# Segment sums handled in pairs through both halves of the G bank, with a longer message ring, z sharing h1's buffer, and a shifted node schedule

A Trainium2 kernel in raw Bass, reviewed for correctness before it was run.

## The reference

~~~python
import numpy as np
import jax
import jax.numpy as jnp
def _softmax(x, axis=-1):
    return jax.nn.softmax(x, axis=axis)
def _gelu(x):
    return jax.nn.gelu(x, approximate=True)
def _silu(x):
    return jax.nn.silu(x)
def _sigmoid(x):
    return jax.nn.sigmoid(x)
def _layernorm(x, axis=-1, eps=1e-05):
    m = jnp.mean(x, axis=axis, keepdims=True)
    v = jnp.var(x, axis=axis, keepdims=True)
    return (x - m) / jnp.sqrt(v + eps)
def _scatter_add(tgt, idx, src, axis=0):
    return tgt.at[idx].add(src)
def _segment_sum(src, seg, n):
    return jax.ops.segment_sum(src, seg, n)
kernel_name = 'mk_gnn_resnorm_d1_gnn_r8_62d724'
def setup_inputs(seed: int=0):
    np.random.seed(seed)
    _w = jnp.asarray
    def _rec_inputs():
        import jax
        import jax.numpy as jnp
        _gk = jax.random.key(seed)
        x = -0.0003929 + 0.9999 * jax.random.normal(jax.random.fold_in(_gk, 1), (8192, 256), jnp.float32)
        src = jax.random.randint(jax.random.fold_in(_gk, 2), (131072,), 0, 8192, jnp.int32)
        dst = jax.random.randint(jax.random.fold_in(_gk, 3), (131072,), 0, 8192, jnp.int32)
        _o = jnp.argsort(dst, stable=True)
        src = src[_o]
        dst = dst[_o]
        edge_attr_64 = 8.74812e-05 + 1.00005 * jax.random.normal(jax.random.fold_in(_gk, 12), (131072, 64), jnp.float32)
        return (x, src, dst, edge_attr_64)
    x, src, dst, edge_attr_64 = _rec_inputs()
    def _L0_gnn_setup():
        import math
        import jax, jax.numpy as jnp
        import numpy as np
        N, C, E, ED, B, H = (8192, 256, 131072, 64, 256, 4)
        NPG = N // B
        BN_EPS = 1e-05
        def _bn(h, gamma, beta):
            return h * (gamma / jnp.sqrt(1.0 + BN_EPS)) + beta
        key = jax.random.key(seed)
        ks = jax.random.split(key, 16)
        g = lambda k, shape, fan: (jax.random.normal(k, shape) / np.sqrt(fan)).astype(jnp.float32)
        x = jax.random.normal(ks[0], (N, C), dtype=jnp.float32)
        edge_index = jax.random.randint(ks[1], (2, E), 0, N)
        edge_attr = jax.random.normal(ks[2], (E, ED), dtype=jnp.float32)
        batch = jnp.repeat(jnp.arange(B), NPG)
        return {'x': x, 'edge_attr': edge_attr, 'w_e': g(ks[3], (ED, C), ED), 'b_e': jnp.zeros((C,), jnp.float32), 'w1': g(ks[4], (C, C), C), 'b1': jnp.zeros((C,), jnp.float32), 'w2': g(ks[5], (C, C), C), 'b2': jnp.zeros((C,), jnp.float32), 'bn1_g': jnp.ones((C,), jnp.float32), 'bn1_b': jnp.zeros((C,), jnp.float32), 'in_w': g(ks[6], (3 * C, C), C), 'in_b': jnp.zeros((3 * C,), jnp.float32), 'out_w': g(ks[7], (C, C), C), 'out_b': jnp.zeros((C,), jnp.float32), 'bn2_g': jnp.ones((C,), jnp.float32), 'bn2_b': jnp.zeros((C,), jnp.float32), 'm_w1': g(ks[8], (C, 2 * C), C), 'm_b1': jnp.zeros((2 * C,), jnp.float32), 'm_w2': g(ks[9], (2 * C, C), 2 * C), 'm_b2': jnp.zeros((C,), jnp.float32), 'bn3_g': jnp.ones((C,), jnp.float32), 'bn3_b': jnp.zeros((C,), jnp.float32), 'edge_index': edge_index, 'batch': batch}
    _L0_gnn_all = _L0_gnn_setup()
    _L0_gnn_in = {k: v for k, v in _L0_gnn_all.items() if k in ('w_e', 'b_e', 'w1', 'b1', 'w2', 'b2', 'bn1_g', 'bn1_b', 'in_w', 'in_b', 'out_w', 'out_b', 'bn2_g', 'bn2_b', 'm_w1', 'm_b1', 'm_w2', 'm_b2', 'bn3_g', 'bn3_b')}
    del _L0_gnn_all
    return {'x': x, 'src': src, 'dst': dst, 'edge_attr_64': edge_attr_64, 'L0_gnn_w_e': _L0_gnn_in['w_e'], 'L0_gnn_b_e': _L0_gnn_in['b_e'], 'L0_gnn_w1': _L0_gnn_in['w1'], 'L0_gnn_b1': _L0_gnn_in['b1'], 'L0_gnn_w2': _L0_gnn_in['w2'], 'L0_gnn_b2': _L0_gnn_in['b2'], 'L0_gnn_bn1_g': _L0_gnn_in['bn1_g'], 'L0_gnn_bn1_b': _L0_gnn_in['bn1_b'], 'L0_gnn_in_w': _L0_gnn_in['in_w'], 'L0_gnn_in_b': _L0_gnn_in['in_b'], 'L0_gnn_out_w': _L0_gnn_in['out_w'], 'L0_gnn_out_b': _L0_gnn_in['out_b'], 'L0_gnn_bn2_g': _L0_gnn_in['bn2_g'], 'L0_gnn_bn2_b': _L0_gnn_in['bn2_b'], 'L0_gnn_m_w1': _L0_gnn_in['m_w1'], 'L0_gnn_m_b1': _L0_gnn_in['m_b1'], 'L0_gnn_m_w2': _L0_gnn_in['m_w2'], 'L0_gnn_m_b2': _L0_gnn_in['m_b2'], 'L0_gnn_bn3_g': _L0_gnn_in['bn3_g'], 'L0_gnn_bn3_b': _L0_gnn_in['bn3_b']}
def reference(x, src, dst, edge_attr_64, L0_gnn_w_e, L0_gnn_b_e, L0_gnn_w1, L0_gnn_b1, L0_gnn_w2, L0_gnn_b2, L0_gnn_bn1_g, L0_gnn_bn1_b, L0_gnn_in_w, L0_gnn_in_b, L0_gnn_out_w, L0_gnn_out_b, L0_gnn_bn2_g, L0_gnn_bn2_b, L0_gnn_m_w1, L0_gnn_m_b1, L0_gnn_m_w2, L0_gnn_m_b2, L0_gnn_bn3_g, L0_gnn_bn3_b):
    import jax
    import jax.numpy as jnp
    def _L0_gnn_ref(x, edge_attr, w_e, b_e, w1, b1, w2, b2, bn1_g, bn1_b, in_w, in_b, out_w, out_b, bn2_g, bn2_b, m_w1, m_b1, m_w2, m_b2, bn3_g, bn3_b, edge_index, batch):
        import math
        import jax, jax.numpy as jnp
        import numpy as np
        N, C, E, ED, B, H = (8192, 256, 131072, 64, 256, 4)
        NPG = N // B
        BN_EPS = 1e-05
        def _bn(h, gamma, beta):
            return h * (gamma / jnp.sqrt(1.0 + BN_EPS)) + beta
        src, dst = (edge_index[0], edge_index[1])
        ea = edge_attr @ w_e + b_e
        msg = jax.nn.relu(x[src] + ea)
        agg = jax.ops.segment_sum(msg, dst, num_segments=N)
        t = x + agg
        h_local = jax.nn.relu(t @ w1 + b1) @ w2 + b2
        h_local = _bn(h_local + x, bn1_g, bn1_b)
        hd = x.reshape(B, NPG, C)
        qkv = hd @ in_w.T + in_b
        q, k, v = jnp.split(qkv, 3, axis=-1)
        dh = C // H
        rs = lambda a: a.reshape(B, NPG, H, dh).transpose(0, 2, 1, 3)
        q, k, v = (rs(q), rs(k), rs(v))
        scores = jnp.einsum('bhqd,bhkd->bhqk', q, k) / np.sqrt(dh)
        attn = jax.nn.softmax(scores, axis=-1)
        o = jnp.einsum('bhqk,bhkd->bhqd', attn, v).transpose(0, 2, 1, 3).reshape(B, NPG, C)
        h_attn = (o @ out_w.T + out_b).reshape(N, C)
        h_attn = _bn(h_attn + x, bn2_g, bn2_b)
        out = h_local + h_attn
        out = out + (jax.nn.relu(out @ m_w1 + m_b1) @ m_w2 + m_b2)
        return _bn(out, bn3_g, bn3_b)
    edge_index = jnp.stack([src, dst])
    batch0 = jnp.zeros((8192,), jnp.int32)
    x = _layernorm(x + _L0_gnn_ref(x, edge_attr_64, L0_gnn_w_e, L0_gnn_b_e, L0_gnn_w1, L0_gnn_b1, L0_gnn_w2, L0_gnn_b2, L0_gnn_bn1_g, L0_gnn_bn1_b, L0_gnn_in_w, L0_gnn_in_b, L0_gnn_out_w, L0_gnn_out_b, L0_gnn_bn2_g, L0_gnn_bn2_b, L0_gnn_m_w1, L0_gnn_m_b1, L0_gnn_m_w2, L0_gnn_m_b2, L0_gnn_bn3_g, L0_gnn_bn3_b, edge_index, batch0), axis=-1)
    return x
_drawn_inputs = setup_inputs
def setup_inputs(seed=0):
    import zlib
    import numpy as np
    out = dict(_drawn_inputs(seed))
    spreads = {'L0_gnn_b_e': (0.0, 0.1),
     'L0_gnn_b1': (0.0, 0.724),
     'L0_gnn_b2': (0.0, 0.568),
     'L0_gnn_bn1_g': (1.0, 0.2),
     'L0_gnn_bn1_b': (0.0, 0.624),
     'L0_gnn_in_b': (0.0, 0.464),
     'L0_gnn_out_b': (0.0, 0.577),
     'L0_gnn_bn2_g': (1.0, 0.554),
     'L0_gnn_bn2_b': (0.0, 0.637),
     'L0_gnn_m_b1': (0.0, 0.8),
     'L0_gnn_m_b2': (0.0, 0.697),
     'L0_gnn_bn3_g': (1.0, 0.2),
     'L0_gnn_bn3_b': (0.0, 0.8)}
    factors = {}
    for name, (base, spread) in spreads.items():
        noise = np.random.default_rng([zlib.crc32(name.encode()), seed]).standard_normal(out[name].shape)
        drawn = base * np.exp(spread * noise) if base else spread * noise
        out[name] = jnp.asarray(drawn.astype(out[name].dtype))
    for name, factor in factors.items():
        out[name] = (out[name] * factor).astype(out[name].dtype)
    return out
~~~

## The kernel before

This version passed the check below.

Parts that the change does not touch are left out, as marked.

~~~python
from contextlib import ExitStack
import concourse.bass as bass
from concourse import mybir
fp32 = mybir.dt.float32
i32 = mybir.dt.int32
ALU = mybir.AluOpType
ACT = mybir.ActivationFunctionType
AX = mybir.AxisListType
N, C, E, ED = 8192, 256, 131072, 64
H, NPG = 4, 32
DH = C // H
CC = C // 128
P = 128
TG = 8
GE = TG * P
NG = E // GE
PG = TG // 2
NP = NG * PG
IT = 32
GI = NG // IT
TI = GI * PG // 2
ND = NP // 2
NB = N // IT
NX = 8
NM = 8
NEA = 3
AHEAD = 3
SLACK = 1
BN_SCALE = 1.0 / (1.0 + 1e-5) ** 0.5
LN_EPS = 1e-5
PER = N // NG
SUB = 2
TS = TG // SUB
W = P // SUB
FULL = 512
NJ = N // FULL
RB = FULL // P
V_INB, V_B1, V_B2, V_G1, V_A1, V_OB, V_G2, V_A2, V_MB1, V_MB2, V_G3, V_A3 = (
    0, 6, 8, 10, 12, 14, 16, 18, 20, 24, 26, 28)
NV = 30
NXT, NOT = 3, 2
SCALE_TURN, FOLD_TURN, BIAS_TURN = 9, 11, 12
HEADS = {"q": (0, 1), "k": (2, 3), "sc": (4, 5, 7, 8), "soft": (6, 9), "v": (10, 11),
         "av": (13, 15)}
HEADS_EARLY = {"q": (0, 1), "k": (2, 3), "sc": (4, 5, 6, 7), "soft": (6, 8), "v": (8, 9),
               "av": (10, 11)}
def heads_base(J):
    return max(16 * J - 12, 12 * J)
BLOCKS = [(FULL * J, FULL) for J in range(12)] + [
    (6144 + 256 * n, 256) for n in range(6)] + [(7680 + 128 * n, 128) for n in range(4)]
NODES = {"w1": (0, 1), "B": (3, 5), "z": (4, 6), "m1": (7, 8, 9, 10), "m2": (11, 13),
         "T": (14, 15), "log": (15, 16), "y": (16, 17), "xn": (8, 9), "out": (17, 18)}
NODES_256 = {"w1": (0,), "B": (1,), "z": (2,), "m1": (2, 3), "m2": (4,), "T": (5,), "log": (6,),
             "y": (7,), "xn": (2,), "out": (8,)}
FIRST_256 = {12: 213, 13: 219, 14: 225, 15: 231, 16: 237, 17: 245}
NODES_128 = {
    18: {"w1": (249,), "B": (250,), "z": (251,), "m1": (251,), "m2": (252,), "T": (253,),
         "log": (254,), "y": (255,), "xn": (249,), "out": (256,)},
    19: {"w1": (252,), "B": (253,), "z": (254,), "m1": (254,), "m2": (255,), "T": (256,),
         "log": (257,), "y": (258,), "xn": (), "out": (259,)},
    20: {"w1": (256,), "B": (257,), "z": (258,), "m1": (258,), "m2": (259,), "T": (260,),
         "log": (261,), "y": (262,), "xn": (254,), "out": (263,)},
    21: {"w1": (257,), "B": (258,), "z": (259,), "m1": (259,), "m2": (260,), "T": (261,),
         "log": (261,), "y": (262,), "xn": (), "out": (263,)},
}
LASTB = 21
SUMS = {(2 * n + 3 if n < NG - 4 else 2 * n + 2): n for n in range(NG)}
TURNS = 264
CHUNKS = {"w1": CC, "B": CC, "m1": 2 * CC, "m2": CC}
def uses(b, stage):
    w = BLOCKS[b][1]
    if stage == "T":
        return max(1, w // 256)
    return max(1, CHUNKS[stage] * w // FULL)
def before(b, stage):
    return sum(uses(n, stage) for n in range(b))
def chunks(b, stage, use):
    w = BLOCKS[b][1]
    per = CHUNKS[stage] // uses(b, stage)
    return [(per * use + n, slice(n * w, (n + 1) * w)) for n in range(per)]
def nodes_in(turn, stages):
    found = []
    for b in range(len(BLOCKS)):
        if b < 12:
            plan, base = NODES, 16 * b + 21
        elif b < 18:
            plan, base = NODES_256, FIRST_256[b]
        else:
            plan, base = NODES_128[b], 0
        found += [(b, s, n) for s in stages for n, at in enumerate(plan[s]) if base + at == turn]
    return found
def heads_in(turn, stages):
    found = []
    for J in range(NJ):
        plan = HEADS_EARLY if J < 3 else HEADS
        found += [(J, s, n) for s in stages for n, at in enumerate(plan[s])
                  if heads_base(J) + at == turn]
    return found
def covering(first, last):
    return max(b for b, (n0, w) in enumerate(BLOCKS) if n0 < last and n0 + w > first)
def stores_before(unit):
    return sum(2 if 256 * u >= 7680 else 1 for u in range(unit % 2, unit, 2))
class Kept:
    pass
def gnn_layer(nc, t, out):
    k = Kept()
    k.t, k.out = t, out
    k.sum_dram = nc.dram_tensor("sum_dram", (N, C), fp32, kind="Internal").ap()
    k.oT_dram = nc.dram_tensor("oT_dram", (IT, P, CC, NB), fp32, kind="Internal").ap()
    with ExitStack() as ctx:
        def sb(name, shape, dt=fp32):
            return ctx.enter_context(nc.sbuf_tensor(name, shape, dt))
        k.bank = [ctx.enter_context(nc.psum_tensor(f"bank{n}", [P, 512], fp32)) for n in range(8)]
        k.EA, k.G = k.bank[0:4], k.bank[4]
        k.X = k.bank[5:8]
        k.XA, k.XN, k.KB = k.X
        k.aggT = sb("aggT", [P, CC, N])
        k.ident, k.iota = sb("ident", [P, P]), sb("iota", [P, W])
        k.even, k.eps = sb("even", [P, 1]), sb("eps", [P, 1])
        k.vecT = sb("vecT", [P, NV])
# ... lines 121 to 124 left out
        k.lohi = sb("lohi", [P, 6, SUB])
        k.bad = sb("bad", [P, 1])
        k.srcs = sb("srcs", [P, NG * TG], i32)
        k.rel = sb("rel", [P, NG, TG])
        k.we = sb("we", [P, C])
        k.iwT, k.owT = sb("iwT", [P, CC, 3 * C]), sb("owT", [P, CC, C])
        k.w1, k.w2 = sb("w1", [P, CC, C]), sb("w2", [P, CC, C])
        k.m1, k.m2 = sb("m1", [P, CC, 2 * C]), sb("m2", [P, 4, C])
        k.xg = sb("xg", [P, NX, 2 * C])
        k.ea = sb("ea", [P, NEA, 4 * P])
        k.msg = sb("msg", [P, NM, 2 * C])
        k.onehot = sb("onehot", [P, 2, TG, W])
        k.agg = sb("agg", [P, C])
        k.be_rows = k.agg
        k.xT = sb("xT", [P, NXT, CC, FULL])
        k.qT = sb("qT", [P, CC, FULL])
        k.kbd = sb("kbd", [P, CC, RB, 2, P])
        k.vn = k.qT[:, :, :].rearrange("p c (a n) -> p (c a) n", n=C)
        k.dif, k.probT = sb("dif", [P, RB, H, NPG]), sb("probT", [P, 2, 2 * H, P])
        k.ex = k.prob = k.dif
        k.mx, k.sm, k.rs = sb("mx", [P, H]), sb("sm", [P, 2 * H]), sb("rs", [P, 2 * H])
        k.oT = sb("oT", [P, NOT, CC, FULL])
        k.h1, k.o = sb("h1", [P, CC, FULL]), sb("o", [P, CC, FULL])
        k.z, k.h2 = sb("z", [P, CC, FULL]), sb("h2", [P, 4, FULL])
        k.xn = sb("xn", [P, 2, 2, C])
        k.y = k.xn
        k.dst_g = k.h2[:, 0:2, :].rearrange("p c n -> p (c n)").bitcast(i32)
        k.dst_p = k.oT[:, 0, :, :].rearrange("p c (g t) -> p (c g) t", t=TG).bitcast(i32)
        k.gammas = k.xn[:, :, :, :].rearrange("p a b c -> p (a b) c")[:, 0:3, :]
        k.stats, k.mv = sb("stats", [P, 2, 2, 6]), sb("mv", [P, 2, 2, 2])
        k.logv, k.root = sb("logv", [P, 2, 2]), sb("root", [P, 2, 2])
        k.rstd, k.fix = sb("rstd", [P, 2]), sb("fix", [P, 2])
        program(nc, k)
def program(nc, k):
    t, EA, G, KB = k.t, k.EA, k.G, k.KB
    aggT, ident, vecT, s12 = k.aggT, k.ident, k.vecT, k.s12
    xg, ea, msg, onehot = k.xg, k.ea, k.msg, k.onehot
    with ExitStack() as ctx:
        def sem(name):
            return ctx.enter_context(nc.semaphore(name))
        s_src, s_src2, s_dstg, s_dstp = (sem(f"s_{n}_loaded") for n in (
            "src", "src_rest", "dst_groups", "dst_tiles"))
        s_we, s_vec, s_in, s_ow, s_w1, s_w2, s_m1, s_m2, s_gam = (
            sem(f"s_{n}_loaded") for n in ("we", "vectors", "in_w", "out_w", "w1", "w2",
                                           "m1", "m2", "gammas"))
        s_ber, s_kbd = sem("s_be_rows_loaded"), sem("s_kbd_cleared")
        s_ident, s_set, s_own = sem("s_ident"), sem("s_banks_set"), sem("s_setup_chain")
# ... lines 172 to 216 left out
        def _(sp):
# ... lines 218 to 221 left out
            def load_xT(J):
                if J >= NXT:
                    last = covering((J - NXT) * FULL, (J - NXT + 1) * FULL)
                    sp.wait_ge(s_o, before(last + 1, "B"))
                for two in range(2):
                    sp.dma_start(k.xT[:, J % NXT, :, two * NB:(two + 1) * NB],
# ... lines 228 to 242 left out
            for turn in range(TURNS):
# ... lines 244 to 257 left out
                for b, stage, use in nodes_in(turn, ("out", "xn")):
                    unit, sub = rows(b, use)
                    if stage == "out":
                        row = BLOCKS[b][0] + use * 256
                        count = (sub.stop - sub.start) * P
                        sp.wait_ge(s_y, before(b, "T") + use + 1)
                        sp.dma_start(k.out[row:row + count, :].rearrange("(b p) c -> p b c", p=P),
                                     k.y[:, unit % 2, sub, :]).then_inc(s_out[unit % 2], 16)
                    else:
                        if unit < 2:
# ... lines 268 to 283 left out
        def _(pool):
            nc.gpsimd.memset(ident[:, :], 0.0).then_inc(s_ident, 1)
            pool.wait_ge(s_ident, 1)
            nc.gpsimd.affine_select(out=ident[:, :], in_=ident[:, :], compare_op=ALU.not_equal,
# ... lines 288 to 293 left out
            for q in range(NP):
                if q == 0:
                    pool.wait_ge(s_src, 16)
                if q == 8 * PG:
                    pool.wait_ge(s_src2, 16)
                if q >= NX and q % 2 == 0:
                    pool.wait_ge(s_seed, q - NX + 2)
                for n in range(2):
                    at = 2 * q + n
                    pool.indirect_dma_start(
                        xg[:, q % NX, n * C:(n + 1) * C], None,
                        t["x"],
                        bass.IndirectOffsetOnAxis(k.srcs[:, at:at + 1], 0)
                    ).then_inc(s_xg[q % NX], 16)
            with pool.If(pool.value_load(k.bad_i[0:1, 0:1], min_val=0, max_val=1) > 0):
# ... lines 309 to 311 left out
        def _(act):
            nc.scalar.preload_act_table_set("natural_log_exp_and_others")
            act.dma_start(k.be_rows[:, :], t["be_rows"]).then_inc(s_ber, 16)
            act.dma_start(k.we[:, :], t["we"]).then_inc(s_we, 16)
            act.dma_start(vecT[:, :], t["vec"]).then_inc(s_vec, 16)
            act.dma_start(k.iwT[:, :, :], t["in_w"]).then_inc(s_in, 16)
            act.dma_start(k.gammas[:, :, :], t["gammas"]).then_inc(s_gam, 16)
            act.dma_start(k.owT[:, :, :], t["out_w"]).then_inc(s_ow, 16)
            act.dma_start(k.w1[:, :, :], t["w1"]).then_inc(s_w1, 16)
            act.dma_start(k.w2[:, :, :], t["w2"]).then_inc(s_w2, 16)
            act.dma_start(k.m1[:, :, :], t["m1"]).then_inc(s_m1, 16)
            act.dma_start(k.m2[:, :, :], t["m2"]).then_inc(s_m2, 16)
            def message(q):
                act.wait_ge(s_prod, q // 2 + 1)
                nc.scalar.activation(msg[:, q % NM, :], EA[q % 4][:, :], ACT.Relu
                                     ).then_inc(s_msg, 1)
            def copy_agg(n):
                act.wait_ge(s_seg, n + 1)
                nc.scalar.copy(k.agg[:, :], G[:, 0:C]).then_inc(s_agg, 1)
            def attention(J, stage, n):
                X = k.XA
                if stage == "q":
                    if J == 0 and n == 0:
                        act.wait_ge(s_vec, 16)
                    act.wait_ge(s_qk, 4 * J + n + 1)
                    nc.scalar.activation(k.qT[:, n, :], X[:, :], ACT.Identity,
                                         bias=vecT[:, V_INB + n:V_INB + n + 1]).then_inc(s_qkc, 1)
                if stage == "k":
                    if J == 0 and n == 0:
                        act.wait_ge(s_kbd, 1)
                    act.wait_ge(s_qk, 4 * J + 2 + n + 1)
                    for h in range(2):
                        of = slice(h * DH, (h + 1) * DH)
                        ins = nc.scalar.activation(
                            k.kbd[of, n, :, h, :], X[of, :].rearrange("p (r n) -> p r n", n=P),
                            ACT.Identity, bias=vecT[of, V_INB + 2 + n:V_INB + 3 + n])
                    ins.then_inc(s_qkc, 1)
                if stage == "soft":
# ... lines 350 to 353 left out
                if stage == "v":
                    act.wait_ge(s_v, 2 * J + n + 1)
                    nc.scalar.copy(k.vn[:, 2 * n:2 * n + 2, :].rearrange("p b c -> p (b c)"),
                                   X[:, :]).then_inc(s_vc, 1)
                if stage == "av":
                    act.wait_ge(s_av, 2 * J + n + 1)
                    if J >= NOT and n == 0:
                        act.wait_ge(s_ost[J % NOT], 32 * (J // NOT))
                    nc.scalar.copy(k.oT[:, J % NOT, :, n * NB:(n + 1) * NB],
                                   X[:, :].rearrange("p (c n) -> p c n", c=CC)).then_inc(s_oc, 1)
            def node(b, stage, use):
                at = cols(b)
                if stage == "w1":
                    act.wait_ge(s_p1, before(b, "w1") + use + 1)
                    for c, of in chunks(b, "w1", use):
                        ins = nc.scalar.activation(k.h1[:, c, at], bank(b, "w1")[:, of], ACT.Relu,
                                                   bias=vecT[:, V_B1 + c:V_B1 + c + 1])
                    ins.then_inc(s_h1, 1)
                if stage == "z":
                    act.wait_ge(s_o, before(b, "B") + use + 1)
                    if b == 0 and use == 0:
                        act.wait_ge(s_bias, 1)
                    for c, _ in chunks(b, "B", use):
                        ins = nc.scalar.activation(k.z[:, c, at], k.o[:, c, at], ACT.Identity,
                                                   bias=k.c3[:, c:c + 1], scale=s12[:, 4 + c:5 + c])
                    ins.then_inc(s_z, 1)
                if stage == "m1":
                    act.wait_ge(s_p3, before(b, "m1") + use + 1)
                    for c, of in chunks(b, "m1", use):
                        ins = nc.scalar.activation(k.h2[:, c, at], bank(b, "m1")[:, of], ACT.Relu,
                                                   bias=k.mb1[:, c:c + 1])
                    ins.then_inc(s_h2, 1)
                if stage == "log":
                    v = before(b, "T") + use
                    _, sub = rows(b, use)
                    act.wait_ge(s_mv, v + 1)
                    nc.scalar.activation(k.logv[:, v % 2, sub], k.mv[:, v % 2, sub, 1], ACT.Ln,
                                         bias=k.eps[:, 0:1]).then_inc(s_log, 1)
                    act.wait_ge(s_log, v + 1)
                    nc.scalar.activation(k.root[:, v % 2, sub], k.logv[:, v % 2, sub], ACT.Exp,
                                         scale=-0.5).then_inc(s_root, 1)
            for turn in range(TURNS):
                for q in (2 * turn, 2 * turn + 1):
                    if q < NP:
                        message(q)
                if turn in SUMS:
                    copy_agg(SUMS[turn])
                for J, stage, n in heads_in(turn, ("q", "k", "soft", "v", "av")):
                    attention(J, stage, n)
                for b, stage, use in nodes_in(turn, ("z", "w1", "m1", "log")):
                    node(b, stage, use)
            with act.If(act.value_load(k.bad_i[0:1, 0:1], min_val=0, max_val=1) > 0):
                act.wait_ge(s_go, 1)
                general_scalar(nc, k, g, act)
        @block.vector
        def _(dve):
            made, soft = [0], [0]
            def step_of(ins):
# ... lines 412 to 415 left out
            def soft_of(ins):
                ins.then_inc(s_soft, 1)
                soft[0] += 1
            lo, hi, base, bad, span, off = (k.lohi[:, n, :] for n in range(6))
            even = k.even[:, 0:1].to_broadcast([P, SUB])
            X = k.XN
# ... lines 422 to 424 left out
            dve.wait_ge(s_ber, 16)
            step_of(nc.vector.tensor_copy(KB[:, 0:C], k.be_rows[:, :]))
            dve.wait_ge(s_dstg, 16)
            by_sub = k.dst_g[:, :].rearrange("p (s e) -> p s e", s=SUB)
# ... lines 429 to 526 left out
            def add_agg(n):
                at = [nc.vector.value_load(k.base_i[0:1, sub, n:n + 1], min_val=0, max_val=N - W)
                      for sub in range(SUB)]
                dve.wait_ge(s_aggT, n + 1)
                if n:
                    dve.wait_ge(s_added, n)
                if n == 0:
                    for m in range(AHEAD - 1):
                        dve.wait_ge(s_pre[m], 16)
                block = n // GI + AHEAD - 1
                if n % GI == 0 and block < IT:
                    dve.wait_ge(s_pre[block % 2], 16 * (block // 2 + 1))
                sums = G[:, 0:C].rearrange("p (c n) -> p c n", n=P)
                for sub in range(SUB):
                    if sub:
                        dve.wait_ge(s_half, n + 1)
                    window = aggT[:, :, bass.ds(at[sub], W)]
                    nc.vector.tensor_tensor(window, sums[:, :, sub * W:(sub + 1) * W], window,
                                            ALU.add).then_inc(s_added if sub else s_half, 1)
            def attention(J, stage, n):
                quarter = [slice(m * NPG, (m + 1) * NPG) for m in range(P // NPG)]
                scores = k.XA[:, :].rearrange("p (h n) -> p h n", n=P)
                if stage == "sc":
                    dve.wait_ge(s_sc, 4 * J + n + 1)
                    for g in quarter:
# ... lines 552 to 575 left out
            def node(b, stage, use):
                at = cols(b)
                J, of_slab = part(b)
                if stage == "B":
                    dve.wait_ge(s_p2, before(b, "B") + use + 1)
                    for c, of in chunks(b, "B", use):
                        ins = nc.vector.scalar_tensor_tensor(
                            k.o[:, c, at], k.xT[:, J % NXT, c, of_slab], s12[:, 6 + c:7 + c],
                            bank(b, "B")[:, of], ALU.mult, ALU.add)
                    ins.then_inc(s_o, 1)
                if stage == "m2":
                    dve.wait_ge(s_p4, before(b, "m2") + use + 1)
                    if use == 0:
                        dve.wait_ge(s_z, before(b + 1, "B"))
                    for c, of in chunks(b, "m2", use):
                        ins = nc.vector.tensor_tensor(k.z[:, c, at], bank(b, "m2")[:, of],
# ... lines 592 to 612 left out
                if stage == "y":
                    root, fix, rstd = k.root[:, v % 2, sub], k.fix[:, sub], k.rstd[:, sub]
                    dve.wait_ge(s_root, v + 1)
                    nc.vector.scalar_tensor_tensor(fix, root, -0.5, root, ALU.mult, ALU.mult
# ... lines 617 to 624 left out
                    for n in range(count):
                        m = sub.start + n
                        ins = nc.vector.tensor_scalar(row[:, n, :], row[:, n, :], mv[:, n, 0:1],
                                                      k.rstd[:, m:m + 1], ALU.subtract, ALU.mult)
                    ins.then_inc(s_y, 1)
            seed(0)
            seed(1)
            make_onehot(0)
            for turn in range(TURNS):
                for q in (2 * turn + 2, 2 * turn + 3):
                    if q < NP:
                        seed(q)
                if turn == 0:
                    nc.vector.memset(k.kbd[0:DH, :, :, 1, :], 0.0)
                    nc.vector.memset(k.kbd[DH:P, :, :, 0, :], 0.0).then_inc(s_kbd, 1)
                if turn == 1:
                    step_of(nc.vector.memset(k.probT[:, :, :, :], 0.0))
                    settle()
                if turn - 1 in SUMS:
                    add_agg(SUMS[turn - 1])
                if turn % 2 == 1 and 1 <= turn // 2 < NG:
                    make_onehot(turn // 2)
                weights(turn)
                for J, stage, n in heads_in(turn, ("sc", "soft")):
                    attention(J, stage, n)
                for b, stage, use in nodes_in(turn, ("B", "m2", "T", "y")):
                    node(b, stage, use)
            with dve.If(dve.value_load(k.bad_i[0:1, 0:1], min_val=0, max_val=1) > 0):
                dve.wait_ge(s_go, 1)
                general_vector(nc, k, g, dve)
        @block.tensor
        def _(pe):
            def product(to, blocks, stationary, moving, start=True, stop=True, skip=False):
                for c in range(blocks):
                    ins = nc.tensor.matmul(to, stationary(c), moving(c),
                                           start=start and c == 0, stop=stop and c == blocks - 1,
                                           skip_group_check=skip)
                return ins
            X = k.XN
            pe.wait_ge(s_ident, 2)
            for b in EA:
                for n in range(4):
                    ins = nc.tensor.matmul(b[:, n * P:(n + 1) * P], ident[:, :], ident[:, :],
                                           start=n == 0, stop=n == 3, skip_group_check=True)
            ins.then_inc(s_set, 1)
            pe.wait_ge(s_base, 1)
            for n, row in enumerate((k.lohi[:, 2, 0:1], k.lohi[:, 2, 1:2], k.lohi[:, 0, 0:1])):
                ins = nc.tensor.transpose(X[:, n * P:(n + 1) * P], row.to_broadcast([P, P]),
                                          ident[:, :])
            ins.then_inc(s_baseT, 1)
            pe.wait_ge(s_we, 16)
            def products(d):
# ... lines 677 to 680 left out
                for two in range(2):
                    for pair in range(2):
                        rows = slice(pair * ED, (pair + 1) * ED)
                        at = (2 * h + two) * P
                        ins = nc.tensor.matmul(EA[(2 * d + pair) % 4][:, two * C:(two + 1) * C],
                                               ea[rows, n % NEA, at:at + P], k.we[rows, :],
                                               start=False, stop=True,
                                               skip_group_check=True)
                ins.then_inc(s_prod, 1)
            def sum_group(n):
                pe.wait_ge(s_msg, PG * (n + 1))
                pe.wait_ge(s_oh, n + 1)
                if n:
                    pe.wait_ge(s_added, n)
                for tile in range(TS):
                    for sub in range(SUB):
                        at = sub * TS + tile
                        q, two = PG * n + at // 2, at % 2
                        ins = nc.tensor.matmul(G[sub * W:(sub + 1) * W, 0:C],
                                               onehot[:, n % 2, at, :],
                                               msg[:, q % NM, two * C:(two + 1) * C],
                                               start=tile == 0, stop=tile == TS - 1)
                ins.then_inc(s_seg, 1)
            def transpose_agg(n):
                pe.wait_ge(s_agg, n + 1)
                for c in range(CC):
                    ins = nc.tensor.transpose(G[:, c * P:(c + 1) * P],
                                              k.agg[:, c * P:(c + 1) * P], ident[:, :])
                ins.then_inc(s_aggT, 1)
            def weights(turn):
                if turn == FOLD_TURN:
                    pe.wait_ge(s_scaled, 1)
                    pe.wait_ge(s_vec, 16)
                    pe.wait_ge(s_spread, 1)
                    for b in range(CC):
                        ins = product(X[:, b:b + 1], CC,
                                      lambda c: k.owT[:, c, b * P:(b + 1) * P],
                                      lambda c: vecT[:, V_INB + 4 + c:V_INB + 5 + c])
                    ins.then_inc(s_fold, 1)
                if turn == BIAS_TURN:
                    pe.wait_ge(s_c0, 1)
                    pe.wait_ge(s_m1, 16)
                    for b in range(4):
                        ins = product(X[:, 4 + b:5 + b], CC,
                                      lambda c: k.m1[:, c, b * P:(b + 1) * P],
                                      lambda c: k.c0[:, c:c + 1])
                    ins.then_inc(s_mc, 1)
            def attention(J, stage, n):
                xT, XA = k.xT[:, J % NXT, :, :], k.XA
                if stage in ("q", "k"):
                    m = n if stage == "q" else 2 + n
                    if m == 0:
                        if J == 0:
                            pe.wait_ge(s_in, 16)
                        else:
                            pe.wait_ge(s_oc, 2 * J)
                        pe.wait_ge(s_xT[J % NXT], 32 * (J // NXT + 1))
                    else:
                        pe.wait_ge(s_qkc, 4 * J + m)
                    product(XA[:, :], CC, lambda c: k.iwT[:, c, m * P:(m + 1) * P],
# ... lines 741 to 777 left out
            def node(b, stage, use):
# ... lines 779 to 781 left out
                if stage == "w1":
                    if use:
                        pe.wait_ge(s_h1, before(b, "w1") + use)
                    else:
                        if b == 0:
                            pe.wait_ge(s_w1, 16)
                            pe.wait_ge(s_bias, 1)
                        elif b < 18:
                            pe.wait_ge(s_r, before(b, "T"))
                        elif b == 18:
                            pe.wait_ge(s_oc, 2 * NJ)
                        elif b < LASTB:
                            pe.wait_ge(s_r, before(b - 1, "T"))
                        pe.wait_ge(s_added, min((n0 + w) // PER + SLACK, NG))
                    for c, of in chunks(b, "w1", use):
                        ins = product(to[:, of], CC, lambda a: k.w1[:, a, c * P:(c + 1) * P],
                                      lambda a: aggT[:, a, n0:n0 + w])
                    ins.then_inc(s_p1, 1)
                if stage == "B":
                    early = b == LASTB
                    if use:
                        pe.wait_ge(s_o, before(b, "B") + use)
                    else:
                        pe.wait_ge(s_oc, (n0 + w + NB - 1) // NB)
# ... lines 806 to 810 left out
                    if not use:
                        pe.wait_ge(s_h1, before(b + 1, "w1"))
                    for c, of in chunks(b, "B", use):
                        if not early:
# ... lines 815 to 819 left out
                if stage == "m1":
                    if use:
                        pe.wait_ge(s_h2, before(b, "m1") + use)
                    else:
                        pe.wait_ge(s_o, before(b + 1, "B"))
                    for c, of in chunks(b, "m1", use):
                        ins = product(to[:, of], CC, lambda a: k.m1[:, a, c * P:(c + 1) * P],
                                      lambda a: k.o[:, a, at])
                    ins.then_inc(s_p3, 1)
                if stage == "m2":
                    if use:
                        pe.wait_ge(s_yT, before(b, "m2") + use)
                    else:
                        pe.wait_ge(s_h2, before(b + 1, "m1"))
                    for c, of in chunks(b, "m2", use):
                        ins = product(to[:, of], 4, lambda a: k.m2[:, a, c * P:(c + 1) * P],
                                      lambda a: k.h2[:, a, at])
                    ins.then_inc(s_p4, 1)
                if stage == "T":
                    if use:
                        pe.wait_ge(s_r, before(b, "T") + use)
                    else:
                        pe.wait_ge(s_yT, before(b + 1, "m2"))
                    for n in range(min(w, 256) // P):
                        row = at.start + use * 256 + n * P
                        for c in range(CC):
                            ins = nc.tensor.transpose(to[:, n * C + c * P:n * C + (c + 1) * P],
                                                      k.z[:, c, row:row + P], ident[:, :])
                    ins.then_inc(s_t, 1)
            for turn in range(TURNS):
                if turn < ND:
                    products(turn)
                if turn - 1 in SUMS:
                    transpose_agg(SUMS[turn - 1])
                if turn in SUMS:
                    sum_group(SUMS[turn])
                weights(turn)
                for J, stage, n in heads_in(turn, ("q", "k", "sc", "v", "av")):
                    attention(J, stage, n)
                for b, stage, use in nodes_in(turn, ("T", "m2", "m1", "B", "w1")):
                    node(b, stage, use)
            with pe.If(pe.value_load(k.bad_i[0:1, 0:1], min_val=0, max_val=1) > 0):
                pe.wait_ge(s_go, 1)
                general_tensor(nc, k, g, pe)
class General:
    TILES, BLOCKS = E // P, N // P
    def __init__(self, sem):
        self.init, self.load, self.x, self.rows, self.store = (sem(n) for n in (
            "s_init", "s_tile_loaded", "s_x_rows_g", "s_sum_rows", "s_rows_stored"))
        self.below, self.we, self.dst, self.T, self.featT, self.prod = (sem(n) for n in (
            "s_below", "s_we_g", "s_dst_cast", "s_tile_transposed", "s_featT", "s_product"))
        self.msg, self.sum, self.new, self.chain, self.free = (sem(n) for n in (
            "s_msg", "s_summed", "s_rows_new", "s_general_chain", "s_tile_free"))
        self.turn, self.block, self.blockT, self.placed, self.wl = (sem(n) for n in (
            "s_general_turn", "s_block_loaded", "s_block_transposed", "s_block_placed",
            "s_we_rows"))
        self.nl, self.p1, self.h1, self.p2, self.o, self.z = (sem(n) for n in (
            "s_g_loaded", "s_g_w1", "s_g_h1", "s_g_w2", "s_g_out", "s_g_z"))
        self.p3, self.h2, self.p4, self.norm, self.y, self.out = (sem(n) for n in (
            "s_g_m1", "s_g_h2", "s_g_m2", "s_g_norm", "s_g_y", "s_g_stored"))
        self.log, self.root = sem("s_g_log"), sem("s_g_root")
    @staticmethod
    def buffers(k):
# ... lines 883 to 889 left out
        b.src_i, b.dst_i, b.to_i = (k.dst_g[:, n:n + 1] for n in range(3))
        return b
def general_sync(nc, k, g, sp):
    b, t = General.buffers(k), k.t
# ... lines 894 to 898 left out
    sp.dma_start(b.we[0:ED, :], t["we"][0:ED, :]).then_inc(g.we, 16)
    sp.dma_start(b.we[ED:ED + 1, :], t["be_rows"][0:1, :]).then_inc(g.we, 16)
    with sp.Fori(0, g.TILES) as n:
        sp.wait_ge(g.free, n + 1)
# ... lines 903 to 946 left out
def general_scalar(nc, k, g, act):
    b, X = General.buffers(k), k.X
    with act.Fori(0, g.TILES) as n:
        act.wait_ge(g.T, n + 1)
        nc.scalar.copy(b.featT[0:ED, :], k.bank[0][0:ED, 0:P]).then_inc(g.featT, 1)
    with act.Fori(0, IT) as j:
        act.wait_ge(g.p1, j + 1)
        for c in range(CC):
            ins = nc.scalar.activation(k.h1[:, c, 0:NB], X[2][:, c * NB:(c + 1) * NB], ACT.Relu,
                                       bias=k.vecT[:, V_B1 + c:V_B1 + c + 1])
        ins.then_inc(g.h1, 1)
        act.wait_ge(g.o, j + 1)
        for c in range(CC):
# ... lines 960 to 963 left out
        for c in range(4):
            ins = nc.scalar.activation(k.h2[:, c, 0:NB], X[c // 2][:, c % 2 * NB:(c % 2 + 1) * NB],
                                       ACT.Relu, bias=k.mb1[:, c:c + 1])
        ins.then_inc(g.h2, 1)
        act.wait_ge(g.norm, 6 * j + 3)
        nc.scalar.activation(k.logv[:, 0, :], k.mv[:, 0, :, 1], ACT.Ln, bias=k.eps[:, 0:1]
                             ).then_inc(g.log, 1)
        act.wait_ge(g.log, j + 1)
        nc.scalar.activation(k.root[:, 0, :], k.logv[:, 0, :], ACT.Exp, scale=-0.5).then_inc(g.root, 1)
def general_vector(nc, k, g, dve):
# ... lines 974 to 1047 left out
def general_tensor(nc, k, g, pe):
# ... lines 1049 to 1051 left out
    with pe.Fori(0, g.TILES) as n:
        pe.wait_ge(g.dst, n + 1)
        nc.tensor.transpose(bank[1][:, 0:P], b.dst_f.to_broadcast([P, P]), ident[:, :])
        nc.tensor.transpose(bank[0][0:ED, 0:P], b.feat, ident[:, :]).then_inc(g.T, 1)
        pe.wait_ge(g.featT, n + 1)
        nc.tensor.matmul(bank[2][:, 0:C], b.featT, b.we, start=True, stop=True
                         ).then_inc(g.prod, 1)
        pe.wait_ge(g.msg, 2 * n + 2)
        nc.tensor.matmul(bank[3][:, 0:C], b.same, b.msg, start=True, stop=True).then_inc(g.sum, 1)
    with pe.Fori(0, g.BLOCKS) as n:
        pe.wait_ge(g.block, 16 * n + 16)
# ... lines 1063 to 1073 left out
    with pe.Fori(0, IT) as j:
# ... lines 1075 to 1080 left out
        ins.then_inc(g.p1, 1)
        pe.wait_ge(g.h1, j + 1)
        pe.sem_inc(g.turn, 1)
        for n in range(CC):
# ... lines 1085 to 1095 left out
        ins.then_inc(g.p3, 1)
        pe.wait_ge(g.h2, j + 1)
        pe.wait_ge(g.z, j + 1)
        pe.sem_inc(g.turn, 1)
# ... lines 1100 to 1107 left out
def kernel(**inputs):
# ... lines 1109 to 1136 left out
    for name, a in laid.items():
        a = np.ascontiguousarray(a)
        arrays[f"in_{name}_dram"] = a
        t[name] = nc.dram_tensor(f"in_{name}_dram", a.shape, _mybir.dt.from_np(a.dtype),
                                 kind="ExternalInput").ap()
    out = nc.dram_tensor("out_0_dram", (N, C), fp32, kind="ExternalOutput").ap()
# ... lines 1143 to 1146 left out
~~~

## The change

The change handles the per-group segment sums two at a time. Odd groups use columns 0:C of bank G and even groups use C:2C, so one ScalarE copy evacuates both sums. TensorE then transposes both back, and VectorE adds them into `aggT` one turn later, which takes cross-engine round trips off the schedule. The message ring grows to ten slots because a group may now be summed one turn later; `z` moves into `h1`'s buffer to pay for the space, and the node stages shift by a turn. The last seven groups stay single so that the tail keeps its latency.

~~~diff
--- before.py
+++ after.py
@@ -21,9 +21,9 @@
 TI = GI * PG // 2
 ND = NP // 2
 NB = N // IT
 NX = 8
-NM = 8
+NM = 10
 NEA = 3
 AHEAD = 3
 SLACK = 1
 BN_SCALE = 1.0 / (1.0 + 1e-5) ** 0.5
@@ -47,25 +47,29 @@
 def heads_base(J):
     return max(16 * J - 12, 12 * J)
 BLOCKS = [(FULL * J, FULL) for J in range(12)] + [
     (6144 + 256 * n, 256) for n in range(6)] + [(7680 + 128 * n, 128) for n in range(4)]
-NODES = {"w1": (0, 1), "B": (3, 5), "z": (4, 6), "m1": (7, 8, 9, 10), "m2": (11, 13),
+NODES = {"w1": (0, 1), "B": (3, 5), "z": (6, 7), "m1": (7, 8, 9, 10), "m2": (11, 13),
          "T": (14, 15), "log": (15, 16), "y": (16, 17), "xn": (8, 9), "out": (17, 18)}
 NODES_256 = {"w1": (0,), "B": (1,), "z": (2,), "m1": (2, 3), "m2": (4,), "T": (5,), "log": (6,),
              "y": (7,), "xn": (2,), "out": (8,)}
-FIRST_256 = {12: 213, 13: 219, 14: 225, 15: 231, 16: 237, 17: 245}
+FIRST_256 = {12: 214, 13: 220, 14: 226, 15: 232, 16: 238, 17: 246}
 NODES_128 = {
-    18: {"w1": (249,), "B": (250,), "z": (251,), "m1": (251,), "m2": (252,), "T": (253,),
-         "log": (254,), "y": (255,), "xn": (249,), "out": (256,)},
+    18: {"w1": (250,), "B": (251,), "z": (252,), "m1": (252,), "m2": (253,), "T": (254,),
+         "log": (255,), "y": (256,), "xn": (250,), "out": (257,)},
     19: {"w1": (252,), "B": (253,), "z": (254,), "m1": (254,), "m2": (255,), "T": (256,),
          "log": (257,), "y": (258,), "xn": (), "out": (259,)},
     20: {"w1": (256,), "B": (257,), "z": (258,), "m1": (258,), "m2": (259,), "T": (260,),
          "log": (261,), "y": (262,), "xn": (254,), "out": (263,)},
     21: {"w1": (257,), "B": (258,), "z": (259,), "m1": (259,), "m2": (260,), "T": (261,),
          "log": (261,), "y": (262,), "xn": (), "out": (263,)},
 }
 LASTB = 21
-SUMS = {(2 * n + 3 if n < NG - 4 else 2 * n + 2): n for n in range(NG)}
+PAIRS = 61
+SINGLES = {246: 121, 248: 122, 249: 123, 250: 124, 252: 125, 254: 126, 256: 127}
+SUMS = {4 * m + 2: 2 * m - 1 for m in range(1, PAIRS)}
+SUMS.update({4 * m + 3: 2 * m for m in range(PAIRS)})
+SUMS.update(SINGLES)
 TURNS = 264
 CHUNKS = {"w1": CC, "B": CC, "m1": 2 * CC, "m2": CC}
 def uses(b, stage):
     w = BLOCKS[b][1]
@@ -81,9 +85,9 @@
 def nodes_in(turn, stages):
     found = []
     for b in range(len(BLOCKS)):
         if b < 12:
-            plan, base = NODES, 16 * b + 21
+            plan, base = NODES, 16 * b + 22
         elif b < 18:
             plan, base = NODES_256, FIRST_256[b]
         else:
             plan, base = NODES_128[b], 0
@@ -99,8 +103,12 @@
 def covering(first, last):
     return max(b for b, (n0, w) in enumerate(BLOCKS) if n0 < last and n0 + w > first)
 def stores_before(unit):
     return sum(2 if 256 * u >= 7680 else 1 for u in range(unit % 2, unit, 2))
+def half(n):
+    return slice(0, C) if n % 2 else slice(C, 2 * C)
+def copies(n):
+    return (n + 1) // 2 + 1 if n < 2 * PAIRS - 1 else PAIRS + n - (2 * PAIRS - 1) + 1
 class Kept:
     pass
 def gnn_layer(nc, t, out):
     k = Kept()
@@ -133,10 +141,10 @@
         k.xg = sb("xg", [P, NX, 2 * C])
         k.ea = sb("ea", [P, NEA, 4 * P])
         k.msg = sb("msg", [P, NM, 2 * C])
         k.onehot = sb("onehot", [P, 2, TG, W])
-        k.agg = sb("agg", [P, C])
-        k.be_rows = k.agg
+        k.agg = sb("agg", [P, 2 * C])
+        k.be_rows = k.agg[:, 0:C]
         k.xT = sb("xT", [P, NXT, CC, FULL])
         k.qT = sb("qT", [P, CC, FULL])
         k.kbd = sb("kbd", [P, CC, RB, 2, P])
         k.vn = k.qT[:, :, :].rearrange("p c (a n) -> p (c a) n", n=C)
@@ -144,9 +152,9 @@
         k.ex = k.prob = k.dif
         k.mx, k.sm, k.rs = sb("mx", [P, H]), sb("sm", [P, 2 * H]), sb("rs", [P, 2 * H])
         k.oT = sb("oT", [P, NOT, CC, FULL])
         k.h1, k.o = sb("h1", [P, CC, FULL]), sb("o", [P, CC, FULL])
-        k.z, k.h2 = sb("z", [P, CC, FULL]), sb("h2", [P, 4, FULL])
+        k.z, k.h2 = k.h1, sb("h2", [P, 4, FULL])
         k.xn = sb("xn", [P, 2, 2, C])
         k.y = k.xn
         k.dst_g = k.h2[:, 0:2, :].rearrange("p c n -> p (c n)").bitcast(i32)
         k.dst_p = k.oT[:, 0, :, :].rearrange("p c (g t) -> p (c g) t", t=TG).bitcast(i32)
@@ -325,10 +333,12 @@
                 act.wait_ge(s_prod, q // 2 + 1)
                 nc.scalar.activation(msg[:, q % NM, :], EA[q % 4][:, :], ACT.Relu
                                      ).then_inc(s_msg, 1)
             def copy_agg(n):
+                both = 0 < n < 2 * PAIRS - 1
+                of = slice(0, 2 * C) if both else half(n)
                 act.wait_ge(s_seg, n + 1)
-                nc.scalar.copy(k.agg[:, :], G[:, 0:C]).then_inc(s_agg, 1)
+                nc.scalar.copy(k.agg[:, of], G[:, of]).then_inc(s_agg, 1)
             def attention(J, stage, n):
                 X = k.XA
                 if stage == "q":
                     if J == 0 and n == 0:
@@ -369,9 +379,9 @@
                         ins = nc.scalar.activation(k.h1[:, c, at], bank(b, "w1")[:, of], ACT.Relu,
                                                    bias=vecT[:, V_B1 + c:V_B1 + c + 1])
                     ins.then_inc(s_h1, 1)
                 if stage == "z":
-                    act.wait_ge(s_o, before(b, "B") + use + 1)
+                    act.wait_ge(s_o, before(b + 1, "B"))
                     if b == 0 and use == 0:
                         act.wait_ge(s_bias, 1)
                     for c, _ in chunks(b, "B", use):
                         ins = nc.scalar.activation(k.z[:, c, at], k.o[:, c, at], ACT.Identity,
@@ -395,9 +405,9 @@
             for turn in range(TURNS):
                 for q in (2 * turn, 2 * turn + 1):
                     if q < NP:
                         message(q)
-                if turn in SUMS:
+                if turn in SINGLES or turn in SUMS and turn % 4 == 3:
                     copy_agg(SUMS[turn])
                 for J, stage, n in heads_in(turn, ("q", "k", "soft", "v", "av")):
                     attention(J, stage, n)
                 for b, stage, use in nodes_in(turn, ("z", "w1", "m1", "log")):
@@ -535,9 +545,9 @@
                         dve.wait_ge(s_pre[m], 16)
                 block = n // GI + AHEAD - 1
                 if n % GI == 0 and block < IT:
                     dve.wait_ge(s_pre[block % 2], 16 * (block // 2 + 1))
-                sums = G[:, 0:C].rearrange("p (c n) -> p c n", n=P)
+                sums = G[:, half(n)].rearrange("p (c n) -> p c n", n=P)
                 for sub in range(SUB):
                     if sub:
                         dve.wait_ge(s_half, n + 1)
                     window = aggT[:, :, bass.ds(at[sub], W)]
@@ -639,10 +649,14 @@
                     nc.vector.memset(k.kbd[DH:P, :, :, 0, :], 0.0).then_inc(s_kbd, 1)
                 if turn == 1:
                     step_of(nc.vector.memset(k.probT[:, :, :, :], 0.0))
                     settle()
-                if turn - 1 in SUMS:
-                    add_agg(SUMS[turn - 1])
+                if turn - 1 in SINGLES:
+                    add_agg(SINGLES[turn - 1])
+                elif turn % 4 == 1 and turn >= 5 and turn - 2 in SUMS:
+                    if turn > 5:
+                        add_agg(SUMS[turn - 3])
+                    add_agg(SUMS[turn - 2])
                 if turn % 2 == 1 and 1 <= turn // 2 < NG:
                     make_onehot(turn // 2)
                 weights(turn)
                 for J, stage, n in heads_in(turn, ("sc", "soft")):
@@ -689,24 +703,24 @@
                 ins.then_inc(s_prod, 1)
             def sum_group(n):
                 pe.wait_ge(s_msg, PG * (n + 1))
                 pe.wait_ge(s_oh, n + 1)
-                if n:
+                if n % 2 or n > 2 * PAIRS - 2:
                     pe.wait_ge(s_added, n)
                 for tile in range(TS):
                     for sub in range(SUB):
                         at = sub * TS + tile
                         q, two = PG * n + at // 2, at % 2
-                        ins = nc.tensor.matmul(G[sub * W:(sub + 1) * W, 0:C],
+                        ins = nc.tensor.matmul(G[sub * W:(sub + 1) * W, half(n)],
                                                onehot[:, n % 2, at, :],
                                                msg[:, q % NM, two * C:(two + 1) * C],
                                                start=tile == 0, stop=tile == TS - 1)
                 ins.then_inc(s_seg, 1)
             def transpose_agg(n):
-                pe.wait_ge(s_agg, n + 1)
+                pe.wait_ge(s_agg, copies(n))
                 for c in range(CC):
-                    ins = nc.tensor.transpose(G[:, c * P:(c + 1) * P],
-                                              k.agg[:, c * P:(c + 1) * P], ident[:, :])
+                    at = slice(half(n).start + c * P, half(n).start + (c + 1) * P)
+                    ins = nc.tensor.transpose(G[:, at], k.agg[:, at], ident[:, :])
                 ins.then_inc(s_aggT, 1)
             def weights(turn):
                 if turn == FOLD_TURN:
                     pe.wait_ge(s_scaled, 1)
@@ -848,17 +862,21 @@
                     ins.then_inc(s_t, 1)
             for turn in range(TURNS):
                 if turn < ND:
                     products(turn)
-                if turn - 1 in SUMS:
-                    transpose_agg(SUMS[turn - 1])
+                if turn - 1 in SINGLES:
+                    transpose_agg(SINGLES[turn - 1])
                 if turn in SUMS:
                     sum_group(SUMS[turn])
                 weights(turn)
                 for J, stage, n in heads_in(turn, ("q", "k", "sc", "v", "av")):
                     attention(J, stage, n)
                 for b, stage, use in nodes_in(turn, ("T", "m2", "m1", "B", "w1")):
                     node(b, stage, use)
+                if turn % 4 == 0 and turn // 4 - 1 in range(PAIRS):
+                    if turn > 4:
+                        transpose_agg(SUMS[turn - 2])
+                    transpose_agg(SUMS[turn - 1])
             with pe.If(pe.value_load(k.bad_i[0:1, 0:1], min_val=0, max_val=1) > 0):
                 pe.wait_ge(s_go, 1)
                 general_tensor(nc, k, g, pe)
 class General:
~~~

## The check

The check is the build for the chip, then a run in the instruction-level simulator with its race detector on. The run must end, and the outputs must be finite and agree with the reference within bounds. The ways it can end:

A. it passes
B. a data race: two accesses to the same memory (SBUF, PSUM or DRAM) that nothing orders, a PSUM bank conflict among them
C. a semaphore race: a wait that different increments can meet, or an increment or clear that is not ordered with a wait and can change what the wait sees
D. deadlock or hang: instructions wait on each other for ever, whether the build finds the cycle, the simulator stops, or the run times out
E. NaN or inf turns up in an output or on the way
F. wrong values: finite, but they differ from the reference by more than the check allows
G. a read of memory that was never written or still holds another tile's data, or an access out of bounds
H. the build refuses the kernel: no space, an operand or instruction that the hardware rules do not allow, or a check of the builder such as low-precision accumulation
I. the chip stops the program with an error

## The review, before the run

**Schedule and counts.** Group 0 is summed at turn 3. Pair m (groups 2m-1 and 2m) is summed at 4m+2 and 4m+3, copied at 4m+3, transposed at the end of 4m+4 and added at 4m+5. Groups 121 to 127 are single. Every group appears once on each engine.
- `copies(n)` gives 1 for group 0, 2 for groups 1 and 2, 61 for 119 and 120, and 62 for 121. These match the `s_agg` increments.
- `s_aggT`, `s_added` and `s_half` still rise by one per group, in order.

**msg ring.** `message(q)` waits only on `s_prod`, so group n must be summed before PE turn 2n+5, when slot 4n is written again. Odd pair members run at 2n+4 and even ones at 2n+3. Singles run at 2n+4 or earlier. Safe with `NM = 10`.

**agg.** A copy waits on `s_seg` of a sum that PE issues after the previous transposes, so its overwrite is ordered. Group 0 copies only its own half, so nothing unwritten is read. `be_rows` is consumed in setup.

**onehot.** `make_onehot(2m+1)` at turn 4m+3 needs sum 2m-1, issued at PE turn 4m+2. The adds no longer imply this, so it rests on a wait in lines left out. Such a wait would not deadlock.

**z in h1.** The new `act.wait_ge(s_o, before(b + 1, "B"))` puts z after every B product that reads h1. For b below 18, `pe.wait_ge(s_r, before(b, "T"))` keeps the next h1 after the last transpose of z. Blocks 17/18 and 18/19 overlap in time, so they need disjoint `cols(b)`, which is not shown. Blocks 20/21 already needed disjoint columns.

**w1 against adds.** Block b below 12 needs group 8b+8, added at turn 16b+21; w1 is at 16b+22. Blocks 16 to 21 also work, the last within turn 257. No wait cycle was found.

**Space.** msg gains 4 KiB and agg 1 KiB, while z returns 4 KiB. The visible tensors come to about 209,000 bytes per partition, under the roughly 208 KiB usable.

**PSUM written-bits.** A `start` for the even group clears bits but not the finished odd sums. Nothing accumulates on those afterwards.

**Bank G between PE and VectorE.** This deserves the least trust. All of G is one 2 KiB bank. The old code kept the bank exclusive: one transpose, one add, then `pe.wait_ge(s_added, n)` before the next PE write.

The new PE code issues `transpose_agg(SUMS[turn - 2])` and `transpose_agg(SUMS[turn - 1])` back to back. The second waits only for `copies(n)`, which the first has already met. Its writes to `G[:, C:2C]` therefore follow at once.

VectorE's `add_agg(2m-1)` waits for `dve.wait_ge(s_aggT, n + 1)`, which is 2m. The first transpose alone reaches that value. VectorE then reads `G[:, half(n)]`, columns 0:C, on all 128 partitions while PE may still be writing columns C:2C of the same partitions.

For m = 1, the add of group 1 starts at `s_aggT` = 2, but transpose 2 finishes at 3. The seeds earlier in that VectorE turn depend on products at the start of PE turn 4m+4, not on its end, so they give no order either. PE carries heavy fp32 work before these transposes. VectorE will often already be waiting, and the overlap is then likely to be real.

The Trainium skill's PSUM page says a TensorE write and a VectorE read in one bank and quadrant collide even at disjoint columns. No byte is shared, so only a bank-level check sees it. Making the first add of a pair wait for both transposes would close it.

The other G accesses are ordered. Odd sums wait for `s_added`, even sums follow them on PE, and the copy waits for both.

Chances: A 21%, B 66%, C 1%, D 4%, E 1%, F 2%, G 1%, H 3%, I 1%.

Forecast: B

## The result

The version failed with a data race.

~~~text
PsumBankConflict: PSUM bank conflict (core 0): DVE READ(bank4) and the earlier PE WRITE(bank4) both use PSUM bank 4, partitions 0-31, and nothing orders them: the earlier instruction is PE instruction #105 and engine DVE is only synchronized with PE instructions through #103. Two engines may not access one 2048-byte PSUM bank within the same 32-partition quadrant at the same time, reads included and whether or not their bytes overlap (here partitions 0-127 on PE and 0-127 on DVE): the bank is one single-ported RAM per partition and the hardware does not arbitrate. On trn2 the NEFF runs to completion and NRT reports TRAINIUM_NC_ERROR_TYPE_PSUM_COLLISION (NRT_EXEC_COMPLETED_WITH_ERR, code 1004), a colliding read can return corrupted data and a colliding Activation or DVE write is mostly dropped; measured for every pairing of a PE write, an Activation read or write and a DVE read or write in one block, clean across quadrants and across banks. Order the two with a semaphore wait, or put them on different banks. (neuron-cc's scheduler fences such pairs, in a pass concourse does not run; Tile serializes the accesses to each PSUM bank.)
Prior Instruction I-14025 :  PE Matmult out=[dt.float32@bank4_set+384:[[512, 128], [1, 128]]] in=[dt.float32@ident_set:[[128, 128], [1, 128]], dt.float32@agg_set+384:[[512, 128], [1, 128]]] start_tensor_calc=True stop_tensor_calc=True is_transpose=True tile_size=(128, 128) tile_position=(0, 0)  update:S[s_agg_transposed]++1
Current Instruction I-6347 : DVE TensorTensor out=[dt.float32@aggT_set:R[DVE_tmp_6350][[16384, 128], [8192, 2], [1, 64]]] in=[dt.float32@bank4_set:[[512, 128], [128, 2], [1, 64]], dt.float32@aggT_set:R[DVE_tmp_6350][[16384, 128], [8192, 2], [1, 64]]] op=AluOpType.add  update:S[s_first_half_added]++1
~~~

## The repair

A later version passed the same check. Against the failing version:

~~~diff
--- before.py
+++ after.py
@@ -531,19 +531,19 @@
                     dve.wait_ge(s_seg, n - 1)
                 nc.vector.tensor_tensor(
                     onehot[:, n % 2, :, :],
                     KB[:, C:C + W].unsqueeze(1).to_broadcast([P, TG, W]),
                     k.rel[:, n, :].unsqueeze(2).to_broadcast([P, TG, W]),
                     ALU.is_equal).then_inc(s_oh, 1)
             def add_agg(n):
                 at = [nc.vector.value_load(k.base_i[0:1, sub, n:n + 1], min_val=0, max_val=N - W)
                       for sub in range(SUB)]
-                dve.wait_ge(s_aggT, n + 1)
+                dve.wait_ge(s_aggT, n + 2 if n % 2 and n < 2 * PAIRS - 1 else n + 1)
                 if n:
                     dve.wait_ge(s_added, n)
                 if n == 0:
                     for m in range(AHEAD - 1):
                         dve.wait_ge(s_pre[m], 16)
                 block = n // GI + AHEAD - 1
                 if n % GI == 0 and block < IT:
                     dve.wait_ge(s_pre[block % 2], 16 * (block // 2 + 1))
                 sums = G[:, half(n)].rearrange("p (c n) -> p c n", n=P)
~~~

## Why

**The fault.** Bank G is `k.bank[4]`, a [P, 512] fp32 tensor, so it is exactly one 2 KiB PSUM bank. The change puts odd groups in columns 0:256 and even groups in 256:512 of it (`half(n)`). It then lets TensorE write one half while VectorE may read the other.

At the end of turn 4m+4, TensorE issues two calls back to back:

- `transpose_agg(SUMS[turn - 2])` for odd group 2m-1
- `transpose_agg(SUMS[turn - 1])` for even group 2m

Each waits for `pe.wait_ge(s_agg, copies(n))`. For both members of a pair `copies` gives m+1, so the second call waits for nothing new. Each call adds one to `s_aggT`.

VectorE's add of group 2m-1 waits for `dve.wait_ge(s_aggT, n + 1)`, which is 2m. Group 0 and the earlier pairs have already raised the count to 2m-1, so the odd transpose alone meets the wait. The even transposes come later in TensorE's program and are still unordered with the add.

**The message.** The VectorE instruction reads `bank4_set` from column 0, two runs of 64 columns, and updates `s_first_half_added`. That is the `sub == 0` half of an odd group's add. The TensorE write starts at column 384, which is 256 + 128. That makes it the `c == 1` transpose of an even group, and it carries the `s_aggT` increment.

VectorE is synchronized through #103 and the conflict is with #105. This fits an odd group's last transpose at #103, followed by the even group's two. The columns are disjoint, but both accesses cover partitions 0-127 of one bank.

The first place where this can happen is m = 1: group 1's add waits for 2, and group 2's transposes bring the count to 3. The message does not name the trip. The lines for the score and v products are left out, so #105 cannot be counted out in full.

The old code could not do this. Only one group was in the bank at a time, and the next sum waited for `s_added`.

**The repair.** The one changed line makes an odd member of a pair wait for `n + 2`, that is 2m+1. Only the even group's last transpose brings `s_aggT` to that value, so all four transposes are finished before VectorE touches the bank. This is a true order between the two engines, and it removes the overlap instead of hiding it.

The wait can be met. The even transposes follow the odd ones in TensorE's program and need no add in between. TensorE's next write to G is the sum of the next odd group, which waits for `s_added` of the even add.

The condition `n < 2 * PAIRS - 1` matters. Group 121 is single. In TensorE's order `sum_group(122)`, with its wait for `s_added` at 122, precedes `transpose_agg(122)`. If the add of 121 waited for `s_aggT` at 123, the two engines would wait on each other (not run). Even groups, group 0 included, keep `n + 1`.

The rest of the change stays in the version that passed: the ten-slot message ring, `z` in `h1`'s buffer, the shifted node turns and the single groups. None of it caused this failure.

**Not settled.** No run shows whether the two accesses overlapped in time, or what the failing version would have computed.

## On a chip

It can do harm on trn2. By the Trainium skill's PSUM page, a TensorE write and a VectorE read in one bank and quadrant at once raise `PSUM_COLLISION` even at disjoint columns, the run ends with status 1004, and the read can return wrong data. The code leaves the two free to overlap, but no run on a chip is shown, so how often they would meet is not known.

## The review in hindsight

The review named the fault and chose the right letter. The deciding step was to treat G as one bank, not as two independent halves, and then put numbers on the semaphore: "The first transpose alone reaches that value." It compared that with the second transpose's wait, "which the first has already met", and found nothing else on VectorE that ordered the pair. Its instance, group 1's add at `s_aggT` = 2 while transpose 2 ends at 3, has the same shape as the access pair in the message.

The cure it proposed, "Making the first add of a pair wait for both transposes", is what the repair does.

The onehot point was left to a wait in lines not printed. The repair's context shows `dve.wait_ge(s_seg, n - 1)` there, under a condition that is not printed, and that version passed, which answers the point. The review's safe findings on the message ring, `agg`, `z` and the counts agree with the later pass.

## What to carry to other kernels

When a PSUM bank is split into halves so that two results share it, disjoint columns do not separate engines: check every pair of engines by bank and 32-partition quadrant. When one-at-a-time steps become pairs, recompute each wait that used to mean "the other engine has finished with the bank", because after the change the first of the pair may meet it while the second is still writing. Raise the wait for the first member of each pair, and check for every raised wait that the awaited increment does not itself depend on the waiter.
